# A change to a kernel

A Trainium2 kernel in raw Bass. Each change is traced through the code before it is run; then its result is given, and at the end why.

## The inputs

From the reference program:

~~~python
kernel_name = 'mk_xattn_ffn_d4_seqx_r4_22c72f'
~~~

The reference program's inputs, by name, type and shape:

~~~text
x: float32 [8, 256, 256]
ctx_768: float32 [8, 256, 192]
mask_BxS2_bf1: bool [8, 256]
L0_xattn_Wq: float32 [256, 256]
L0_xattn_Wk: float32 [192, 256]
L0_xattn_Wv: float32 [192, 256]
L0_xattn_Wo: float32 [256, 256]
L0_ffn_Wr: float32 [256, 8]
L0_ffn_W1: float32 [8, 256, 1024]
L0_ffn_W2: float32 [8, 1024, 256]
L1_xattn_Wv: float32 [128, 256]
L1_xattn_bv: float32 [128]
L1_xattn_Wt: float32 [128, 192]
L1_xattn_bt: float32 [128]
L1_ffn_wqkv: float32 [2, 256, 1536]
L1_ffn_q_scale: float32 [2, 64]
L1_ffn_k_scale: float32 [2, 64]
L1_ffn_wo: float32 [2, 512, 256]
L1_ffn_ln_g: float32 [2, 256]
L1_ffn_ln_b: float32 [2, 256]
L1_ffn_w1: float32 [2, 256, 1364]
L1_ffn_b1: float32 [2, 1364]
L1_ffn_w2: float32 [2, 682, 256]
L1_ffn_b2: float32 [2, 256]
L2_xattn_Wq: float32 [256, 256]
L2_xattn_bq: float32 [256]
L2_xattn_Wk: float32 [192, 256]
L2_xattn_bk: float32 [256]
L2_xattn_Wv: float32 [192, 256]
L2_xattn_bv: float32 [256]
L2_xattn_Wo: float32 [256, 256]
L2_xattn_bo: float32 [256]
L2_xattn_scale: float32 [1]
L2_ffn_Wg: float32 [256, 8]
L2_ffn_W1: float32 [8, 256, 1024]
L2_ffn_b1: float32 [8, 1024]
L2_ffn_W2: float32 [8, 1024, 256]
L2_ffn_b2: float32 [8, 256]
L2_ffn_Ws1: float32 [256, 1024]
L2_ffn_bs1: float32 [1024]
L2_ffn_Ws2: float32 [1024, 256]
L2_ffn_bs2: float32 [256]
L3_xattn_Wq: float32 [256, 256]
L3_xattn_Wk: float32 [192, 256]
L3_xattn_Wv: float32 [192, 256]
L3_xattn_Wo: float32 [256, 256]
L3_xattn_bo: float32 [256]
L3_ffn_router_weight: float32 [16, 256]
L3_ffn_router_bias: float32 [16]
L3_ffn_w_gate: float32 [16, 128, 256]
L3_ffn_w_up: float32 [16, 128, 256]
L3_ffn_w_down: float32 [16, 256, 128]
~~~

## The kernel

This version passes the check below. Parts that the changes do not touch are left out, as marked.

~~~python
from contextlib import ExitStack
import numpy as np
import concourse.bass as bass
from concourse import mybir
F32 = mybir.dt.float32
BF16 = mybir.dt.bfloat16
F32R = mybir.dt.float32r
U8, U32, I32 = mybir.dt.uint8, mybir.dt.uint32, mybir.dt.int32
ALU = mybir.AluOpType
ACT = mybir.ActivationFunctionType
AX_X = mybir.AxisListType.X
ds = bass.ds
P = 128
B, S, D = 8, 256, 256
T = B * S
NT = T // P
KD = D // P
DC = 192
KC = [P, DC - P]
GROUP = 512
NG = T // GROUP
TPG = GROUP // P
EPS = 1e-5
HUGE = 1e30
HEADS, HD, SLOT = 16, 16, 32
E, FF = 8, 1024
FC = FF // P
CAP = int(1.25 * T / E)
SLOT_ROWS = -(-(2 * T // P + E - 1) // 8) * 8 * P
E3, I3, NGRP3, TOPG3, TOPK3, SCALED3 = 16, 128, 4, 2, 4, 2.5
HSIM = 128
DEPTH, LH, LD, WIN = 2, 8, 64, 128
INNER = LH * LD
HID = int(D * 4 * 2 / 3)
HC_FF = -(-HID // P)
HPAD = HC_FF * P
QK_SCALE = 8.0
SIGNALS = """dve_step dve_pair pool_step variance powered normed turned xT_put kept mask_step ctx_staged qk_proj
qk_put v_proj v_put scored max_put max_turned q_topped scored_T exped weighed summed o_normed o_turned o_put y_done
# ... lines 40 to 46 stand in the diff
quarter3_back output_weights_in local_weights_in affine_in keys_sent queries_sent rows_set key_weights_in query_weights_in mask_in first_context_in context_in first_x_in x_in ident_in first_keys_in second_keys_in third_keys_in even_queries_in odd_queries_in lower_max_in
upper_max_in lower_max_sent upper_max_sent router_in tile_in""".split()
START = 8
class Signal:
    def __init__(self, sem, base):
        self.sem, self.base = sem, base
    def __call__(self, n):
        return self.sem, self.base + n
    def spent(self, n):
        self.base += n
class Steps:
    def __init__(self, count, i=0, per=0):
        self.count, self.at, self.n = count, i * per, 0
# ... lines 60 to 62 left out
    def settle(self, eng):
        eng.wait_ge(*self.count(self.at + self.n))
# ... lines 65 to 67 left out
class Core:
    def __init__(self, nc, ctx, dram):
        self.nc, self.ctx, self.dram, self.counts, self.tensors = nc, ctx, dram, {}, 0
# ... lines 71 to 74 left out
        self.xT = self.sb("xn_T", [P, KD, T])
# ... lines 76 to 80 left out
        self.ones = self.sb("ones", [P, P])
        self.half = self.sb("pow_half", [P, 2, P])
        self.zero = self.sb("zero", [P, 1, D])
        self.ps = ctx.enter_context(nc.psum_tensor("ps", [P, 8, 512], F32))
    def sb(self, name, shape, dt=F32, ctx=None):
        self.tensors += 1
        return (ctx or self.ctx).enter_context(self.nc.sbuf_tensor(f"{name}_{self.tensors}", shape, dt))
    def sig(self, name):
        return self.counts[name]
    def keep_busy(self, n, bank, wide=3):
        for _ in range(n):
            self.nc.tensor.matmul(self.ps[:, bank, 0:wide * P], self.ones[:],
                                  self.ones[:].unsqueeze(1).to_broadcast([P, wide, P]), start=True, stop=True)
def load_phase(c):
    nc, set_up = c.nc, c.sig("set_up")
    with nc.Block() as block:
# ... lines 97 to 110 left out
        def _(pool):
            raise_signals(pool, 3)
            nc.gpsimd.memset(c.ones[:], 1.0).then_inc(set_up.sem, 1)
# ... lines 114 to 146 left out
def norm_phase(c, transposed=True, fetch=None, router=None):
    nc, ctx = c.nc, ExitStack()
# ... lines 149 to 153 left out
    with ctx:
        def sb(name, shape):
            return c.sb("ln_" + name, shape, ctx=ctx)
# ... lines 157 to 160 left out
        def _(dve):
            step = Steps(stepped)
            for lo, hi in NORM_GROUPS:
                st, at = c.stats[:, lo:hi], (slice(None), slice(lo, hi))
# ... lines 165 to 169 left out
            for n, (lo, hi) in enumerate(NORM_GROUPS):
                dve.wait_ge(*powered(n + 1))
                for t in range(lo, hi):
                    nc.vector.tensor_scalar(c.xn[:, t], c.x[:, t], moments.mean[:, t:t + 1], rstd[:, t:t + 1],
                                            ALU.subtract, ALU.mult).then_inc(normed.sem, 1)
# ... lines 175 to 185 left out
        if transposed:
            @block.tensor
            def _(pe):
                def find_logits(t):
                    wr, n, bank = router
# ... lines 191 to 215 left out
            def _(act):
                for t in range(NT):
                    act.wait_ge(*turned(t + 1))
                    nc.scalar.copy(c.xT[:, :, t * P:(t + 1) * P],
                                   c.ps[:, t % RING, 0:D].rearrange("p (k t) -> p k t", k=KD)).then_inc(put.sem, 1)
    stepped.spent(count[0])
    for sgn, n in ((variance, len(NORM_GROUPS)), (powered, len(NORM_GROUPS)), (normed, NT)):
        sgn.spent(n)
    if transposed:
        turned.spent(NT)
# ... lines 226 to 232 stand in the diff
    raised, raised_put, first_set, first_made = c.sig("stats_raised"), c.sig("raised_put"), c.sig("first_set"), c.sig(
        "first_made")
    normed, turned, put = c.sig("normed"), c.sig("turned"), c.sig("xT_put")
    RING, H = 4, D // 2
    S_BANK, R_BANK, F_BANK = 5, 6, 5
    count = [0]
    with ctx:
        def sb(name, shape):
            return c.sb("sn_" + name, shape, ctx=ctx)
        half, var = sb("half", [P, 2, NT, 2]), sb("var", [P, NT])
# ... lines 243 to 247 left out
        def _(dve):
# ... lines 249 to 255 left out
            at = (slice(None), slice(None))
# ... lines 257 to 262 left out
            for n, (lo, hi) in enumerate(NORM_GROUPS):
                dve.wait_ge(*raised(n + 1))
                raise_bank = c.ps[:, R_BANK + n, 0:2 * NT].rearrange("p (a t) -> p a t", a=2)
                nc.vector.tensor_copy(up[:, :, lo:hi], raise_bank[:, :, lo:hi]).then_inc(raised_put.sem, 1)
                dve.wait_ge(*raised_put(n + 1))
                for t in range(lo, hi):
                    nc.vector.tensor_scalar(zn[:, t, 0:H], z[:, t, 0:H], mr[:, 0, t:t + 1], mr[:, 1, t:t + 1],
                                            ALU.subtract, ALU.mult)
                    nc.vector.tensor_scalar(zn[:, t, H:D], z[:, t, H:D], up[:, 0, t:t + 1], up[:, 1, t:t + 1],
                                            ALU.subtract, ALU.mult).then_inc(normed.sem, 1)
            nc.vector.scalar_tensor_tensor(
                first[:].unsqueeze(2), mr[0:1, 0].rearrange("p (b t) -> p b t", t=2)[:, :, 0:1], -1.0,
                mr[0:1, 1].rearrange("p (b t) -> p b t", t=2)[:, :, 0:1], ALU.mult, ALU.mult).then_inc(first_set.sem, 1)
        @block.gpsimd
        def _(pool):
            for n, (lo, hi) in enumerate(NORM_GROUPS):
# ... lines 279 to 284 stand in the diff
            fetch(sp)
        @block.tensor
        def _(pe):
            down, wrap_down = c.eye[:, P - 1:2 * P - 1], c.eye[96:P, 2 * P - 1:3 * P - 1]
            raise_, wrap_up = c.eye[:, P + 1:2 * P + 1], c.eye[0:32, 1:P + 1]
            c.keep_busy(3, 4)
            pe.wait_ge(*halves(1))
# ... lines 292 to 296 left out
            rows = mr[:].rearrange("p a (b t) -> p a b t", t=2)
# ... lines 298 to 305 left out
            for t in range(NT):
# ... lines 307 to 309 left out
                for k in range(KD):
                    ins = nc.tensor.transpose(c.ps[:, t % RING, k * P:(k + 1) * P], zn[:, t, k * P:(k + 1) * P],
                                              c.ident[:])
                ins.then_inc(turned.sem, 1)
                c.keep_busy(1, 4, 1)
            pe.wait_ge(*first_set(1))
            nc.tensor.matmul(c.ps[:, F_BANK, 0:B], c.ones[0:1, :], first[:], start=True, stop=True
# ... lines 317 to 322 stand in the diff
            for t in range(NT):
                act.wait_ge(*turned(t + 1))
                put_half(c.xT[:, 0, t * P:(t + 1) * P], c.ps[:, t % RING, 0:P], 0)
                n = P - t % 2
                put_half(c.xT[:, 1, t * P + 1:t * P + 1 + n], c.ps[:, t % RING, P:P + n], 1).then_inc(put.sem, 1)
            act.wait_ge(*first_made(1))
            put_half(c.xT[:, 1].rearrange("p (b s) -> p b s", s=S)[:, :, 0], c.ps[:, F_BANK, 0:B], 1)
    stepped.spent(count[0])
    for sgn, n in ((halves, 1), (shifted, 1), (variance, len(NORM_GROUPS)), (powered, len(NORM_GROUPS)),
# ... lines 332 to 334 left out
def xattn_phase(c, tag, masked=False, scale=0.25, biased=False, scale_in=False):
    nc, ctx, dram = c.nc, ExitStack(), c.dram
# ... lines 337 to 340 left out
    (loaded, mstep, k_proj, k_put, k_rest, q_proj, q_put, q_rest, stepped, variance, powered, normed, turned, x_put, v_proj, v_put, scored, max_put, max_turned, topped, scored_T, exped, weighed, o_put, o_turned, inverted, o_normed, on_turned, on_put, y_done, y_added, bias_added) = (
        c.sig(n) for n in names)
# ... lines 343 to 347 left out
    PAIRS, HALF, CH, HPCH, SLOTS = HEADS // 2, HEADS // 2, 4, 4, 8
# ... lines 349 to 351 left out
    consts_set = c.sig("consts_set")
    count = [0]
    ROWS_M = 3 * HD + masked
    MAX_AT = ROWS_M
    ROWS_S = ROWS_M + 1
    K_LOADS = 6 + 2 * masked
    with ctx:
        def sb(name, shape, dt=F32):
            return c.sb("xa_" + name, shape, dt, ctx)
        wq, wk, wv, wo = (sb(n, [P, KD, D]) for n in ("wq", "wk", "wv", "wo"))
# ... lines 362 to 373 left out
        ot, on, onT = sb("ot", [P, 2, CH, S]), sb("on", [P, 2, D]), sb("onT", [P, KD, S])
# ... lines 375 to 378 left out
        x_in, any_key, rows_masked, scaled = [c.sig("first_x_in"), c.sig("x_in")], c.sig("any_key"), c.sig(
# ... lines 380 to 385 left out
        S_BANK, M_BANK, O_BANK, Y_BANK, W_BANK = 0, 3, 5, 6, 7
        @block.gpsimd
        def _(pool):
            if masked:
                nc.gpsimd.memset(consts[:, 1], 1.0)
            nc.gpsimd.memset(consts[:, 0], -1.0).then_inc(consts_set.sem, 1)
            nc.gpsimd.memset(mx[:], 0.0)
            nc.gpsimd.memset(va[:], 1.0).then_inc(mstep.sem, 1)
            if masked:
# ... lines 395 to 397 left out
                pool.wait_ge(*any_key(1))
                nc.gpsimd.tensor_tensor(
                    mbias[:].rearrange("p (b s) -> p b s", b=B), mask[:].rearrange("p (b s) -> p b s", b=B),
                    anyk[0:1].unsqueeze(2).to_broadcast([1, B, S]), ALU.mult).then_inc(rows_masked.sem, 1)
# ... lines 402 to 405 left out
            if biased:
                pool.wait_ge(*loaded(16 * n_loads))
                for b in range(B):
                    pool.wait_ge(*normed(b + 1))
                    xb = c.x[:, 2 * b:2 * b + 2]
                    nc.gpsimd.tensor_tensor(xb, xb, bo[:].to_broadcast([P, 2, D]), ALU.add).then_inc(bias_added.sem, 1)
                pool.wait_ge(*bias_added(B))
# ... lines 413 to 417 left out
        def _(sp):
            sp.dma_start(wk[:], dram[tag + "wk"]).then_inc(kw_in.sem, 16)
            if masked:
                sp.dma_start(mask8[:], dram["mask"].partition_broadcast(P)).then_inc(mask_in.sem, 16)
# ... lines 422 to 427 left out
            if scale_in:
                sp.dma_start(qcol[:], dram[tag + "qcol"]).then_inc(qw_in.sem, 16)
                sp.dma_start(qscale[:], dram[tag + "scale"].partition_broadcast(P)).then_inc(qw_in.sem, 16)
# ... lines 431 to 433 left out
            sp.dma_start(wv[:], dram[tag + "wv"]).then_inc(loaded.sem, 16)
            if biased:
                sp.dma_start(bo[:], dram[tag + "bo"].partition_broadcast(P)).then_inc(loaded.sem, 16)
# ... lines 437 to 444 left out
            def stack_keys(b):
# ... lines 446 to 449 left out
                for j in range(2):
                    for n, part in enumerate((0, 0, 1)):
                        at = 64 * j + HD * n
                        sp.dma_start(ks[at:at + HD, b % K_BUFS].bitcast(F32), parts[part, j]
                                     ).then_inc(k_in[b % 3].sem, 16)
                    if masked:
                        at = 64 * j + 3 * HD
# ... lines 457 to 459 left out
            def stack_queries(b):
# ... lines 461 to 464 left out
                for j in range(2):
                    for n, part in enumerate((0, 1, 0)):
                        at = 64 * j + HD * n
# ... lines 468 to 475 left out
            sp.dma_start(wo[:], dram[tag + "wo"]).then_inc(loaded.sem, 16)
# ... lines 477 to 485 left out
            if masked:
                clear = SLOT_ROWS // P // B
                rows = dram["rows_in"][0:SLOT_ROWS].rearrange("(a p) d -> p a d", p=P)
# ... lines 489 to 499 left out
        def _(pe):
# ... lines 501 to 513 left out
            def project_keys(b):
# ... lines 515 to 523 left out
                ins.then_inc(k_proj.sem, 1)
            def project_queries(b):
# ... lines 526 to 530 left out
                ins.then_inc(q_proj.sem, 1)
            def project_values(b):
# ... lines 533 to 536 left out
                for kt in range(2):
                    at = b * S + kt * P
# ... lines 539 to 556 left out
            def step(b, k):
                for n in (2 * k, 2 * k + 1):
# ... lines 559 to 563 left out
                    if b >= 0:
                        if n % HALF == 0:
                            pe.wait_ge(*max_in[n // HALF](32 * b + 32))
# ... lines 567 to 689 left out
        def _(act):
            bank = c.ps[:, W_BANK].rearrange("p (c t) -> p c t", c=KD)
# ... lines 692 to 724 left out
            def top_queries(b, half):
                act.wait_ge(*max_sent[half](16 * b + 16))
                for j in range(2):
                    at = 64 * j + MAX_AT
# ... lines 729 to 747 left out
            for j in range(2):
                at = 64 * j + MAX_AT
# ... lines 750 to 805 left out
        def _(dve):
            bank = c.ps[:, W_BANK].rearrange("p (c t) -> p c t", c=KD)
            chain = Steps(stepped)
            def find_moments(n):
# ... lines 810 to 815 left out
                st, at = c.stats[:, lo:hi], (slice(None), slice(lo, hi))
# ... lines 817 to 929 left out
    for sgn in (variance, powered):
# ... lines 931 to 938 left out
        for sgn in (mask_in, ident_in, *ctx_in, *x_in):
# ... lines 940 to 942 left out
    for sgn in (k_sent, q_sent):
# ... lines 944 to 950 left out
    for sgn, n in ((k_proj, 1), (k_put, 1), (k_rest, 1), (q_proj, 1), (q_put, 1), (q_rest, 1),
                   (normed, 1), (turned, 1), (x_put, 1), (v_proj, 1), (v_put, 1), (scored, HEADS),
                   (max_put, HEADS), (max_turned, 2), (topped, 2), (scored_T, HEADS), (exped, HEADS), (weighed, CH),
                   (o_put, CH), (o_turned, 2), (inverted, 2), (o_normed, 2), (on_turned, 1), (on_put, 1), (y_done, 1),
                   (y_added, 1)):
        sgn.spent(B * n)
def rank_rule(nc, dve, step, v, gt, eq, tri, rank):
    shape = [P, v.shape[1], v.shape[2], v.shape[2]]
# ... lines 959 to 965 left out
    nc, ctx = c.nc, ExitStack()
    loaded, made, step_s = c.sig("weights_in"), c.sig("logits"), c.sig("dve_step")
    shifted, exped, chosen, counted = c.sig("shifted"), c.sig("exped"), c.sig("chosen"), c.sig("counted")
    with ctx:
        def sb(name, shape):
            return c.sb("ro_" + name, shape, F32, ctx)
# ... lines 972 to 976 left out
        before, run = sb("before", [P, 2, NT, E]), sb("run", [P, NT, E])
        kept, spare, place = sb("kept", [P, NT]), sb("spare", [P, NT]), sb("place", [P, 2, NT])
        total, over = sb("total", [P, E]), sb("over", [P, E, NT - 1])
        n_tiles, first, less = sb("n_tiles", [P, E]), sb("first", [P, E]), sb("less", [P, E, E])
# ... lines 981 to 990 left out
        norm_phase(c, fetch=fetch, router=(wr[:], E, 6))
# ... lines 992 to 1086 left out
    for sgn in (shifted, exped, chosen, counted):
# ... lines 1088 to 1092 left out
        self.c, self.w1, self.w2, self.b1 = c, w1, w2, b1
        self.b2 = c.sb("sh_b2", [1, D], ctx=ctx)
        self.h = c.sb("sh_h", [P, FC, GROUP], ctx=ctx)
        self.w_in = c.sig("shared_in")
        self.h_done, self.h_put, self.y_done, self.y_added = (c.sig("sh_" + n) for n in ("h_done", "h_put", "y_done",
                                                                                        "y_added"))
    def fetch(self, sp):
        for dst, name in ((self.w1, "w1s"), (self.w2, "w2s"), (self.b1, "b1s"), (self.b2[:], "b2s")):
# ... lines 1101 to 1110 left out
    def fall(self, pe, g):
        nc, c = self.c.nc, self.c
        pe.wait_ge(*self.h_put(FC * g + FC))
        pe.wait_ge(*self.y_added(TPG * g))
        for tt in range(TPG):
            out = c.ps[:, 2 + tt, 0:D]
            nc.tensor.matmul(out, c.ones[0:1, :], self.b2[:], start=True, stop=False)
            for f in range(FC):
                ins = nc.tensor.matmul(out, self.h[:, f, tt * P:(tt + 1) * P], self.w2[:, f], start=False,
                                       stop=(f == FC - 1))
            ins.then_inc(self.y_done.sem, 1)
# ... lines 1122 to 1129 left out
        for tt in range(TPG):
# ... lines 1131 to 1136 left out
    def spent(self):
        self.w_in.spent(64)
        self.h_done.spent(FC * NG)
        self.h_put.spent(FC * NG)
        self.y_done.spent(TPG * NG)
        self.y_added.spent(TPG * NG)
def expert_phases(c, tag):
    nc, ctx, first = c.nc, ExitStack(), tag == "L0f_"
    top = 1 if first else 2
    tiles = tile_count(top)
# ... lines 1147 to 1149 left out
    w_in, h_done, h_put = [c.sig("even_expert_in"), c.sig("odd_expert_in")], c.sig("h_done"), c.sig("h_put")
    y_done, y_put, summed = c.sig("y_done"), c.sig("y_put"), c.sig("y_added")
# ... lines 1152 to 1159 left out
        w1 = c.sb("ex_w1", [P, 2, KD, FF], ctx=ctx)
        w2 = c.sb("ex_w2", [P, 2, FC, D], ctx=ctx)
        b1 = c.sb("ex_b1", [P, 2, FC], ctx=ctx)
        b2 = c.sb("ex_b2", [P, 2, D], ctx=ctx)
# ... lines 1164 to 1179 left out
        rows = c.sb("ex_rows", [P, tiles, D], ctx=ctx)
        stage, xT, h = (c.sb("ex_" + n, s, ctx=ctx) for n, s in (("stage", [P, D]), ("xT", [P, KD, P]),
                                                               ("h", [P, FC, P])))
# ... lines 1183 to 1186 left out
        def experts(eng, body, after=None, pairs=(0, E // 2)):
# ... lines 1188 to 1355 left out
    shape = [P, NT * NGRP3, per, per]
# ... lines 1357 to 1381 left out
    HALF = NT // 2
    shape = [P, HALF, n, n]
    for half in range(2):
        at = slice(half * HALF, (half + 1) * HALF)
# ... lines 1386 to 1404 left out
        def sb(name, shape):
            return c.sb("gr_" + name, shape, F32, ctx)
        n, per = E3, E3 // NGRP3
        self.wr, self.cw = sb("wr", [P, KD, n]), sb("cw", [P, NT, n])
        self.tri4, self.tri16, self.bias = sb("tri4", [P, per, per]), sb("tri16", [P, n, n]), sb("bias", [P, 1, n])
        self.score, self.choice, self.hot = (sb(m, [P, NT, n]) for m in ("score", "choice", "hot"))
        self.gt, self.eq, self.rank = sb("gt", [P, NT, n, n]), sb("eq", [P, NT, n, n]), sb("rank", [P, NT, n])
        self.gs, self.grank, self.s = sb("gs", [P, NT, NGRP3]), sb("grank", [P, NT, NGRP3]), sb("s", [P, NT])
def grouped_layer(c):
    nc, ctx = c.nc, ExitStack()
    loaded, made, step_s = c.sig("weights_in"), c.sig("logits"), c.sig("dve_step")
    scored, lead_put, rest_put = c.sig("exped"), c.sig("x_lead_put"), c.sig("x_rest_put")
    w_in = [c.sig("even_expert_in"), c.sig("odd_expert_in")]
    w_lead, w_rest, h_done, gated = c.sig("w_lead_put"), c.sig("w_rest_put"), c.sig("h_done"), c.sig("gated")
    h_put, h_lead, h_rest = c.sig("h_put"), c.sig("h_lead_put"), c.sig("h_rest_put")
    y_done, y_added, joined = c.sig("y_done"), c.sig("y_added"), c.sig("x_joined")
    UP = KD * I3
# ... lines 1422 to 1424 left out
    with ctx:
        q = GroupedRouter(c, ctx)
        xh, xl = (c.sb("ge_" + n, [P, KD, T], F32R, ctx) for n in ("xh", "xl"))
# ... lines 1428 to 1430 left out
        hh, hl = (c.sb("ge_" + n, [P, 2, GROUP], F32R, ctx) for n in ("hh", "hl"))
# ... lines 1432 to 1439 left out
        norm_phase(c, fetch=fetch, router=(q.wr[:], E3, LG_BANK))
# ... lines 1441 to 1501 left out
            def lead(e, par, pair):
                act.wait_ge(*w_in[par](16 * pair + 16))
                if not (isinstance(e, int) and e == 0):
                    act.wait_ge(*y_done((e - 1) * NG * TPG))
                nc.scalar.copy(wh[:, par], w[:, par]).then_inc(w_lead.sem, 1)
# ... lines 1507 to 1536 left out
        def _(pool):
# ... lines 1538 to 1542 left out
            def rest(e, par):
                pool.wait_ge(*w_lead(e + 1))
                nc.gpsimd.tensor_tensor(wl[:, par], w[:, par], wh[:, par].bitcast(F32), ALU.subtract
                                        ).then_inc(w_rest.sem, 1)
# ... lines 1547 to 1609 left out
    for sgn in w_in:
        sgn.spent(16 * E3 // 2)
    for sgn in (w_lead, w_rest):
        sgn.spent(E3)
    for sgn in (h_done, gated, h_put, h_lead, h_rest):
# ... lines 1615 to 1617 left out
def similarity_phase(c):
    nc, ctx = c.nc, ExitStack()
    loaded, projected = c.sig("weights_in"), c.sig("qk_proj")
    squared, summed, rooted, inverted, spread = (c.sig(n) for n in ("squared", "sq_summed", "rooted", "inverted",
                                                                    "spread"))
    dotted, added, step_s = c.sig("y_done"), c.sig("y_added"), c.sig("dve_step")
    H = B // 2
    count = [0]
    with ctx:
        def sb(name, shape):
            return c.sb("si_" + name, shape, F32, ctx)
# ... lines 1629 to 1632 left out
        def fetch(sp):
            sp.dma_start(w[:], c.dram["L1x_w"]).then_inc(loaded.sem, 16)
            sp.dma_start(b[:], c.dram["L1x_b"]).then_inc(loaded.sem, 16)
        norm_phase(c, fetch=fetch)
# ... lines 1637 to 1639 left out
        def _(pe):
            def project(s):
                bank = c.ps[:, s % 2, :]
                pe.wait_ge(*squared(s - 1))
                cols = slice(s * S, (s + 1) * S)
# ... lines 1645 to 1682 left out
        def _(act):
            act.wait_ge(*loaded(32))
            for s in range(B):
                act.wait_ge(*projected(s + 1))
                act.wait_ge(*summed(s - 1))
                for side in range(2):
                    part = c.ps[:, s % 2, side * S:(side + 1) * S]
                    nc.scalar.activation(vt[:, s, side], part, ACT.Identity, bias=b[:, side:side + 1])
                    ins = nc.scalar.activation(sq[:, s % 2, side * S:(side + 1) * S], part, ACT.Square,
                                               bias=b[:, side:side + 1])
# ... lines 1693 to 1708 left out
        def _(dve):
            step = Steps(step_s)
            for s in range(B):
                if s % H == 0:
                    half = s // H
                    at = slice(half * H, (half + 1) * H)
# ... lines 1715 to 1734 left out
    for sgn in (rooted, inverted):
        sgn.spent(2)
    for sgn in (projected, squared, summed, spread, dotted, added):
        sgn.spent(B)
def local_projections(c, d, z, qT, kT, v, t1, t2, wqkv, w_in, fetch):
    nc, ctx, dram = c.nc, ExitStack(), c.dram
# ... lines 1741 to 1745 left out
    HALF = LD // 2
    with ctx:
        def sb(name, shape):
            return c.sb("lp_" + name, shape, F32, ctx)
# ... lines 1750 to 1881 left out
        def _(dve):
# ... lines 1883 to 1894 left out
            with dve.Fori(0, B) as i:
                step = Steps(step_s, i, 4)
                for tt in range(2):
# ... lines 1898 to 1904 left out
                    nc.vector.tensor_tensor(
                        t1[:, tt].rearrange("p a (h d) -> p (a h) d", d=LD),
                        c.ps[:, 3 * tt:3 * tt + 2, :].rearrange("p a (h d) -> p (a h) d", d=LD),
                        rn[:, tt].unsqueeze(2).to_broadcast([P, 2 * LH, LD]), ALU.mult).then_inc(lengthed.sem, 1)
# ... lines 1909 to 1916 left out
    for sgn, n in ((z_staged, 1), (h_turned, 1), (h_put, 1), (qkv_done, 2), (squared, 2), (v_put, 2), (summed, 2),
                   (rooted, 2), (lengthed, 2), (q_rot, 2), (k_rot, 2), (qk_turned, 4), (qk_put, 4)):
        sgn.spent(B * n)
def local_weighing(c, d, z, zstats, qT, kT, v, wo, mask, w, w_in):
    nc, ctx, dram = c.nc, ExitStack(), c.dram
# ... lines 1922 to 1924 left out
     weighed, o_put, y_done, added) = (c.sig(n) for n in names)
    HC = INNER // P
    AHEAD = 4
    with ctx:
        def sb(name, shape, dt=F32):
            return c.sb("lw_" + name, shape, dt, ctx)
# ... lines 1931 to 1944 left out
        def _(sp):
            sp.dma_start(w[:], dram["L1f_w1"][d]).then_inc(w_in.sem, 16)
        @block.gpsimd
        def _(pool):
            with pool.Fori(0, B) as i:
                for hc in range(HC):
                    pool.wait_ge(*scored(LH * (i - 1) + 2 * hc + 2))
                    nc.gpsimd.tensor_copy(qst[:, hc], qT[:, hc, ds(i * S, S)])
                    nc.gpsimd.tensor_copy(kst[:, hc], kT[:, hc, ds(i * S, S)]).then_inc(q_staged.sem, 1)
                pool.wait_ge(*weighed(LH // 2 * i))
                nc.gpsimd.tensor_copy(vst[:], v[:, ds(2 * i, 2)]).then_inc(v_staged.sem, 1)
# ... lines 1956 to 1958 left out
        def _(pe):
            c.keep_busy(2, 0)
            pe.wait_ge(*pair_s(2))
            def score(i, h):
# ... lines 1963 to 1965 left out
                bank = c.ps[:, 1 + h % AHEAD, :]
# ... lines 1967 to 1978 left out
            def weigh(i, hc):
                pe.wait_ge(*p_put(LH * i + 2 * hc + 2))
                if hc == 0:
                    pe.wait_ge(*v_staged(i + 1))
                    pe.wait_ge(*o_put(2 * i))
                    pe.wait_ge(*added(2 * i))
# ... lines 1985 to 1992 left out
            def output(i):
# ... lines 1994 to 1998 left out
                ins.then_inc(y_done.sem, 1)
# ... lines 2000 to 2021 left out
        def _(act):
            def weights(i, h):
                act.wait_ge(*negated(LH * i + h + 1))
                act.wait_ge(*p_turned(LH * i + h + 1 - AHEAD))
                for n, (lo, hi) in enumerate(SPLIT):
                    ins = nc.scalar.activation(pr[:, h % AHEAD, lo:hi], c.ps[:, 1 + h % AHEAD, lo:hi], ACT.Exp,
                                               bias=nm[:, h, n:n + 1], accum_out=rs[:, h, n:n + 1])
                ins.then_inc(exped.sem, 1)
            def put(i, h):
                act.wait_ge(*p_turned(LH * i + h + 1))
                act.wait_ge(*weighed(LH // 2 * i + h // 2))
                nc.scalar.copy(pT[:, h % 2], c.ps[:, 7 * (1 - h % 2), 0:3 * WIN]).then_inc(p_put.sem, 1)
            def put_o(i, n):
                act.wait_ge(*weighed(LH // 2 * i + 2 * n + 2))
                act.wait_ge(*y_done(i))
# ... lines 2037 to 2058 left out
        def _(dve):
            dve.wait_ge(*loaded(32))
# ... lines 2061 to 2083 left out
            def sequence(i, more):
# ... lines 2085 to 2089 left out
                dve.wait_ge(*y_done(i + 1))
                for qt in range(2):
                    zt = z[:, ds(2 * i + qt, 1)].squeeze(1)
                    nc.vector.tensor_tensor(zt, zt, c.ps[:, 5, qt * D:(qt + 1) * D], ALU.add).then_inc(added.sem, 1)
                for qt in range(2):
                    dve.wait_ge(*added(2 * i + qt + 1))
# ... lines 2096 to 2112 left out
def local_attention(c, d, z, zstats, w, w_in):
    with ExitStack() as ctx:
        qT, kT = (c.sb("la_" + n, [P, INNER // P, T], ctx=ctx) for n in ("qT", "kT"))
        v = c.sb("la_v", [P, NT, INNER], ctx=ctx)
        wo, mask = c.sb("la_wo", [P, INNER // P, D], ctx=ctx), c.sb("la_mask", [P, 3 * WIN], ctx=ctx)
        def fetch(sp):
            sp.dma_start(wo[:], c.dram["L1f_wo"][d]).then_inc(c.sig("output_weights_in").sem, 16)
# ... lines 2120 to 2122 left out
        w_in.spent(16)
        local_weighing(c, d, z, zstats, qT, kT, v, wo, mask, w, w_in)
def local_ff(c, d, z, zstats, w1, w1_in, last):
    nc, ctx, dram = c.nc, ExitStack(), c.dram
    loaded, affine_in, joined = c.sig("weights_in"), c.sig("affine_in"), c.sig("x_joined")
    h_done, gated, h_put = c.sig("h_done"), c.sig("gated"), c.sig("h_put")
    y_done, added = c.sig("y_done"), c.sig("y_added")
    with ctx:
# ... lines 2131 to 2153 stand in the diff
            with eng.Fori(0, NG // 2 - 1) as i:
                for s in range(2):
                    group(2 * i + s, s, True)
            for g in range(NG - 2, NG):
                group(g, g % 2, g + 1 < NG)
        @block.tensor
# ... lines 2160 to 2193 stand in the diff
        def _(act):
            def lead_x(g):
                cols = slice(g * GROUP, (g + 1) * GROUP)
                nc.scalar.copy(xh[:, :, cols], c.xT[:, :, cols]).then_inc(x_lead.sem, 1)
            def group(g, s, more):
                for f in range(NH):
# ... lines 2200 to 2214 stand in the diff
                lead_x(g)
            groups(act, group)
# ... lines 2217 to 2237 stand in the diff
        def _(dve):
# ... lines 2239 to 2253 stand in the diff
                    nc.vector.tensor_tensor(zt, zt, c.ps[:, 4 + tt, 0:D], ALU.add).then_inc(added.sem, 1)
                if last:
# ... lines 2256 to 2265 stand in the diff
            groups(dve, group)
        if not last:
            @block.sync
            def _(sp):
                sp.wait_ge(*w_rest(NH))
# ... lines 2271 to 2284 stand in the diff
    with ExitStack() as ctx:
        w = c.sb("lo_w", [P, KD, 3 * INNER], ctx=ctx)
        assert 2 * HPAD == 3 * INNER
        w_in, zstats = c.sig("local_weights_in"), c.sb("lo_stats", [P, NT, 2, 2, 3], ctx=ctx)
        def fetch(sp):
            sp.dma_start(w[:], c.dram["L1f_wqkv"][0]).then_inc(w_in.sem, 16)
        norm_phase(c, transposed=False, fetch=fetch)
        for d in range(DEPTH):
            local_attention(c, d, c.xn, zstats, w, w_in)
            local_ff(c, d, c.xn, zstats, w, w_in, last=(d == DEPTH - 1))
def _more_layouts(a, o):
    f4 = np.float32
# ... lines 2297 to 2307 left out
    o["L2f_w1s"], o["L2f_w2s"] = _chunked(a["L2_ffn_Ws1"]), _chunked(a["L2_ffn_Ws2"])
    o["L2f_b1s"], o["L2f_b2s"] = a["L2_ffn_bs1"].reshape(FC, P).T, a["L2_ffn_bs2"][None]
    o["tile_edges"] = (P * np.arange(1, NT, dtype=f4))[None]
    o["own_row"] = (SLOT_ROWS + np.arange(T, dtype=f4)).reshape(NT, P).T
    o["L3f_wr"] = _chunked(a["L3_ffn_router_weight"].T)
    o["L3f_bias"] = a["L3_ffn_router_bias"].reshape(1, 1, E3)
    gu = [a["L3_ffn_w_" + n].swapaxes(1, 2).reshape(E3, KD, P, I3).swapaxes(1, 2).reshape(E3, P, KD * I3)
          for n in ("gate", "up")]
# ... lines 2316 to 2329 stand in the diff
    q, k = np.arange(P)[:, None], np.arange(P)[None]
    off = lambda seen: np.where(seen, 0.0, -HUGE).astype(f4)
    o["window"] = np.concatenate([off(k <= q), off(k >= q), off(k <= q)], 1)
def _rope():
    f4 = np.float32
    half = np.arange(0, LD, 2, dtype=f4)
    t = np.arange(S, dtype=f4)
    freqs = t[:, None] * (f4(1.0) / f4(10000.0) ** (half / f4(LD)))[None]
# ... lines 2338 to 2363 left out
def _chunked(a, rows=P):
    n = -(-a.shape[0] // rows)
    out = np.zeros((n * rows,) + a.shape[1:], a.dtype)
    out[:a.shape[0]] = a
    return out.reshape((n, rows) + a.shape[1:]).swapaxes(0, 1)
def _layouts(inp):
    f4 = np.float32
# ... lines 2371 to 2406 left out
~~~

## The check

Each version is built for the chip and then run in the instruction-level simulator with its race detector on. The run must end, and the outputs must be finite and agree with the reference within bounds. A version can fail by a data race, a semaphore race, a deadlock, NaN or inf, wrong values, a read of memory that it has not written, or a refusal by the build. The simulator fills memory that was never written with NaN and refuses most reads of bytes that still belong to an earlier tile. The race detector takes semaphore waits and drains, with what follows from them, as order. Queue order serves between TensorE's matmuls and transposes, except in the row-tile case below; on another engine it does not order a compute instruction's write after an earlier compute instruction's read, whatever the distance. It also counts as data races, when nothing orders them, two engines on one PSUM bank and 32-partition quadrant, reads included; two matmuls from different row tiles of one tiling mode into one bank and quadrant; and two Pool instructions in which different Q7 cores both read or both write the same 16 partitions, the cores being counted from each operand's start partition. A wait on an engine's compute instruction covers its earlier compute instructions. Most reads of SBUF or PSUM bytes last written under another tensor's name are refused, padding included.

## Change 1, to the kernel above

~~~diff
--- before.py
+++ after.py
@@ -40,7 +40,7 @@
 y_added logits logitsT_put shifted chosen counted h_done h_put gated expert_used squared sq_summed rooted z_staged
 h_turned qkv_done lengthed q_rotated k_rotated qk_turned max_negated p_turned p_put inverted set_up
 q_rest_put k_rest_put spread y_put q_staged v_staged p_normed x_lead_put
-x_rest_put w_lead_put w_rest_put h_lead_put h_rest_put k_proj k_put q_proj q_put consts_set any_key mask_rows_set wq_scaled on_turned on_put bias_added halves_joined halves_shifted stats_raised raised_put first_set
+x_rest_put first_x_rest_put w_lead_put w_rest_put h_lead_put h_rest_put k_proj k_put q_proj q_put consts_set any_key mask_rows_set wq_scaled on_turned on_put bias_added halves_joined halves_shifted stats_raised raised_put first_set
 first_made x_joined sh_h_done sh_h_put sh_y_done sh_y_added""".split()
 DMA_SIGNALS = """loaded weights_in even_expert_in odd_expert_in shifted_in stored shared_in
 rows_sent scratch_zeroed even_part_in odd_part_in tile_stored quarter0_back quarter1_back quarter2_back
@@ -226,7 +226,7 @@
         put.spent(NT)
     if router:
         router_in.spent(16)
-def shifted_norm_phase(c, z, zstats, w_in, affine, fetch):
+def shifted_norm_phase(c, z, zstats, w_in, affine, fetch, lead, rest):
     nc, ctx = c.nc, ExitStack()
     stepped, halves, shifted = c.sig("dve_step"), c.sig("halves_joined"), c.sig("halves_shifted")
     variance, powered = c.sig("variance"), c.sig("powered")
@@ -279,6 +279,7 @@
                 pool.wait_ge(*variance(n + 1))
                 nc.gpsimd.tensor_tensor(mr[:, 1, lo:hi], var[:, lo:hi], c.half[:, 1, lo:hi], ALU.pow
                                         ).then_inc(powered.sem, 1)
+            rest(pool)
             pool.wait_ge(*powered(len(NORM_GROUPS)))
         @block.sync
         def _(sp):
@@ -317,6 +318,7 @@
                              ).then_inc(first_made.sem, 1)
         @block.scalar
         def _(act):
+            lead(act)
             act.wait_ge(*w_in(16))
             def put_half(dst, src, k):
                 return nc.scalar.activation(dst, src, ACT.Identity, scale=affine[:, 0, k:k + 1], bias=affine[:, 1, k:k + 1])
@@ -2131,23 +2133,42 @@
         def sb(name, shape):
             return c.sb("lf_" + name, shape, F32, ctx)
         w2 = sb("w2", [P, HC_FF, D])
-        b1, b2, affine = sb("b1", [P, 2, HC_FF]), sb("b2", [1, D]), sb("affine", [P, 2, KD])
+        b1, b2, affine = sb("b1", [P, 2, HC_FF]), sb("b2", [P, D]), sb("affine", [P, 2, KD])
         def fetch(sp):
             sp.dma_start(affine[:], dram["L1f_affine"][d]).then_inc(affine_in.sem, 16)
-            for dst, name in ((b1, "b1"), (w2, "w2"), (b2, "b2")):
+            for dst, name in ((b1, "b1"), (w2, "w2")):
                 sp.dma_start(dst[:], dram["L1f_" + name][d]).then_inc(loaded.sem, 16)
-        shifted_norm_phase(c, z, zstats, affine_in, affine, fetch)
-        affine_in.spent(16)
-        NH = HC_FF
-        gs, h = sb("gs", [P, 2, GROUP]), sb("h", [P, 2, GROUP])
-        (xh, xl), (w1h, w1l), (w2h, w2l), (hh, hl) = (
-            [c.sb(f"lf_{n}_{part}", shape, F32R, ctx) for part in ("lead", "less")] for n, shape in (
-                ("x", [P, KD, T]), ("w1", [P, KD, 2 * HPAD]), ("w2", [P, NH, D]), ("h", [P, NH + 1, GROUP])))
+            sp.dma_start(b2[:], dram["L1f_b2"][d].partition_broadcast(P)).then_inc(loaded.sem, 16)
+        NH, HALF, PAIRED = HC_FF, P // 2, (HC_FF - 1) * 2 * P
         x_lead, x_rest, w_lead, w_rest, h_lead, h_rest = (c.sig(n) for n in (
             "x_lead_put", "x_rest_put", "w_lead_put", "w_rest_put", "h_lead_put", "h_rest_put"))
+        w1h, w1l = [c.sb("lf_w1_" + part, [P, KD, PAIRED + P], F32R, ctx) for part in ("lead", "less")]
+        bias_in, first_rest = c.sig("bias_added"), c.sig("first_x_rest_put")
+        def chunk_of(w, f):
+            if f == NH - 1:
+                return w[:, :, PAIRED:PAIRED + P]
+            return w[:, :, 0:PAIRED].rearrange("p k (a n) -> p k a n", a=2)[:, :, :, f * P:(f + 1) * P]
+        def lead_w(act):
+            act.wait_ge(*w1_in(16))
+            for f in range(NH):
+                nc.scalar.copy(chunk_of(w1h, f), chunk_of(w1, f)).then_inc(w_lead.sem, 1)
+        def rest_w(pool):
+            for f in range(NH):
+                pool.wait_ge(*w_lead(f + 1))
+                nc.gpsimd.tensor_tensor(chunk_of(w1l, f), chunk_of(w1, f), chunk_of(w1h, f).bitcast(F32), ALU.subtract
+                                        ).then_inc(w_rest.sem, 1)
+            pool.wait_ge(*w_rest(NH))
+        shifted_norm_phase(c, z, zstats, affine_in, affine, fetch, lead_w, rest_w)
+        affine_in.spent(16)
+        gs, h = sb("gs", [P, 2, GROUP]), sb("h", [P, 2, GROUP])
+        (xh, xl), (w2h, w2l), (hh, hl) = (
+            [c.sb(f"lf_{n}_{part}", shape, F32R, ctx) for part in ("lead", "less")] for n, shape in (
+                ("x", [P, KD, T]), ("w2", [P, NH, D]), ("h", [P, NH + 1, GROUP])))
         block = ctx.enter_context(nc.Block(no_gpsimd_drain=True))
-        def chunk_of(w, f):
-            return w.rearrange("p k (a n) -> p k a n", a=2)[:, :, :, f * P:(f + 1) * P]
+        def bank(f, side):
+            return 2 * (f % 2) + (side if f < NH - 1 else 0)
+        def rows_of(f, side):
+            return slice(0, P) if f < NH - 1 else slice(side * HALF, (side + 1) * HALF)
         def slot(s, f):
             return f if f or not s else NH
         def groups(eng, group):
@@ -2160,34 +2181,37 @@
         def _(pe):
             def rise(g, s, f):
                 pe.wait_ge(*h_put(NH * g + f - 1))
-                pe.wait_ge(*w_rest(f + 1))
                 if f == 0:
-                    pe.wait_ge(*x_rest(g + 1))
-                for side in range(2):
+                    pe.wait_ge(*(first_rest(1) if isinstance(g, int) and g == 0 else x_rest(g)))
+                for side in range(2 if f < NH - 1 else 1):
+                    at = (side * (NH - 1) + f) * P if f < NH - 1 else PAIRED
                     for a, (wp, xp) in enumerate(((w1h, xh), (w1h, xl), (w1l, xh))):
                         for k in range(KD):
-                            at = side * HPAD + f * P
-                            ins = nc.tensor.matmul(c.ps[:, 2 * (f % 2) + side, :], wp[:, k, at:at + P],
+                            ins = nc.tensor.matmul(c.ps[:, bank(f, side), :], wp[:, k, at:at + P],
                                                    xp[:, k, ds(g * GROUP, GROUP)], start=(a == 0 and k == 0),
                                                    stop=(a == 2 and k == KD - 1))
                 ins.then_inc(h_done.sem, 1)
+            def fall(g, s, f):
+                pe.wait_ge(*h_rest(NH * g + f + 1))
+                if f == 0:
+                    pe.wait_ge(*added(TPG * g))
+                part = rows_of(f, 0)
+                for tt in range(TPG):
+                    rows = slice(tt * P, (tt + 1) * P)
+                    for a, (hp, wp) in enumerate(((hh, w2h), (hl, w2h), (hh, w2l))):
+                        ins = nc.tensor.matmul(c.ps[:, 4 + tt, 0:D], hp[part, slot(s, f), rows], wp[part, f],
+                                               start=(f == 0 and a == 0), stop=(f == NH - 1 and a == 2))
+                    if f == NH - 1:
+                        ins.then_inc(y_done.sem, 1)
             def group(g, s, more):
                 for f in range(1, NH):
                     rise(g, s, f)
                 if more:
                     rise(g + 1, 1 - s, 0)
                 pe.wait_ge(*w_rest(NH + 1))
-                pe.wait_ge(*h_rest(NH * g + NH))
-                pe.wait_ge(*added(TPG * g))
-                for tt in range(TPG):
-                    rows = slice(tt * P, (tt + 1) * P)
-                    nc.tensor.matmul(c.ps[:, 4 + tt, 0:D], c.ones[0:1, :], b2[:], start=True, stop=False)
-                    for f in range(NH):
-                        for a, (hp, wp) in enumerate(((hh, w2h), (hl, w2h), (hh, w2l))):
-                            ins = nc.tensor.matmul(c.ps[:, 4 + tt, 0:D], hp[:, slot(s, f), rows], wp[:, f], start=False,
-                                                   stop=(f == NH - 1 and a == 2))
-                    ins.then_inc(y_done.sem, 1)
-            c.keep_busy(8, 4)
+                for f in range(NH):
+                    fall(g, s, f)
+            c.keep_busy(3, 4)
             rise(0, 0, 0)
             groups(pe, group)
         @block.scalar
@@ -2200,15 +2224,13 @@
                     n = NH * g + f
                     act.wait_ge(*h_done(n + 1))
                     act.wait_ge(*h_put(n - 1))
-                    nc.scalar.activation(gs[:, f % 2], c.ps[:, 2 * (f % 2) + 1, :], ACT.Gelu,
-                                         bias=b1[:, 1, f:f + 1]).then_inc(gated.sem, 1)
+                    part, gate = rows_of(f, 0), rows_of(f, 1)
+                    nc.scalar.activation(gs[part, f % 2], c.ps[gate, bank(f, 1), :], ACT.Gelu,
+                                         bias=b1[gate, 1, f:f + 1]).then_inc(gated.sem, 1)
                     act.wait_ge(*h_put(n + 1))
                     act.wait_ge(*y_done(TPG * (g if f else g - 1)))
-                    nc.scalar.copy(hh[:, slot(s, f)], h[:, f % 2]).then_inc(h_lead.sem, 1)
+                    nc.scalar.copy(hh[part, slot(s, f)], h[part, f % 2]).then_inc(h_lead.sem, 1)
             lead_x(0)
-            act.wait_ge(*w1_in(16))
-            for f in range(NH):
-                nc.scalar.copy(chunk_of(w1h[:], f), chunk_of(w1[:], f)).then_inc(w_lead.sem, 1)
             act.wait_ge(*loaded(48))
             nc.scalar.copy(w2h[:], w2[:]).then_inc(w_lead.sem, 1)
             for g in range(1, NG):
@@ -2217,21 +2239,29 @@
         @block.gpsimd
         def _(pool):
             def group(g, s, more):
+                tiles = ds(g * TPG, TPG)
                 for f in range(NH):
+                    part = rows_of(f, 0)
                     pool.wait_ge(*h_lead(NH * g + f + 1))
-                    nc.gpsimd.tensor_tensor(hl[:, slot(s, f)], h[:, f % 2], hh[:, slot(s, f)].bitcast(F32), ALU.subtract
-                                            ).then_inc(h_rest.sem, 1)
-                    if last and f == 1:
-                        tiles = ds(g * TPG, TPG)
+                    nc.gpsimd.tensor_tensor(hl[part, slot(s, f)], h[part, f % 2], hh[part, slot(s, f)].bitcast(F32),
+                                            ALU.subtract).then_inc(h_rest.sem, 1)
+                    if f == 1:
+                        nc.gpsimd.tensor_tensor(z[:, tiles], z[:, tiles],
+                                                b2[:].unsqueeze(1).to_broadcast([P, TPG, D]), ALU.add
+                                                ).then_inc(bias_in.sem, 1)
+                    if last and f == 3:
+                        pool.wait_ge(*bias_in(g + 1))
                         nc.gpsimd.tensor_tensor(c.x[:, tiles], c.x[:, tiles], z[:, tiles], ALU.add
                                                 ).then_inc(joined.sem, 1)
-            for g in range(NG):
+            for g in range(1, NG):
                 cols = slice(g * GROUP, (g + 1) * GROUP)
                 pool.wait_ge(*x_lead(g + 1))
                 nc.gpsimd.tensor_tensor(xl[:, :, cols], c.xT[:, :, cols], xh[:, :, cols].bitcast(F32), ALU.subtract
                                         ).then_inc(x_rest.sem, 1)
+            pool.wait_ge(*loaded(48))
             groups(pool, group)
             pool.wait_ge(*h_rest(NH * NG))
+            pool.wait_ge(*bias_in(NG))
             if last:
                 pool.wait_ge(*joined(NG))
         @block.vector
@@ -2239,15 +2269,15 @@
             def multiply(g, s, f):
                 dve.wait_ge(*gated(NH * g + f + 1))
                 dve.wait_ge(*h_rest(NH * g + f - 1))
-                nc.vector.scalar_tensor_tensor(h[:, f % 2], c.ps[:, 2 * (f % 2), :], b1[:, 0, f:f + 1], gs[:, f % 2],
-                                               ALU.add, ALU.mult).then_inc(h_put.sem, 1)
+                part = rows_of(f, 0)
+                nc.vector.scalar_tensor_tensor(h[part, f % 2], c.ps[part, bank(f, 0), :], b1[part, 0, f:f + 1],
+                                               gs[part, f % 2], ALU.add, ALU.mult).then_inc(h_put.sem, 1)
             def group(g, s, more):
                 for f in range(1, NH):
                     multiply(g, s, f)
                 if more:
                     multiply(g + 1, 1 - s, 0)
-                if last:
-                    dve.wait_ge(*joined(g + 1))
+                dve.wait_ge(*(joined if last else bias_in)(g + 1))
                 for tt in range(TPG):
                     dve.wait_ge(*y_done(TPG * g + tt + 1))
                     zt = (c.x if last else z)[:, ds(g * TPG + tt, 1)].squeeze(1)
@@ -2256,10 +2286,9 @@
                     dve.wait_ge(*added(TPG * g + TPG))
                     for tt in range(TPG):
                         tile_stats(c, g * TPG + tt)
-            for f in range(NH):
-                dve.wait_ge(*w_lead(f + 1))
-                nc.vector.tensor_tensor(chunk_of(w1l[:], f), chunk_of(w1[:], f), chunk_of(w1h[:], f).bitcast(F32),
-                                        ALU.subtract).then_inc(w_rest.sem, 1)
+            dve.wait_ge(*x_lead(1))
+            nc.vector.tensor_tensor(xl[:, :, 0:GROUP], c.xT[:, :, 0:GROUP], xh[:, :, 0:GROUP].bitcast(F32), ALU.subtract
+                                    ).then_inc(first_rest.sem, 1)
             dve.wait_ge(*w_lead(NH + 1))
             nc.vector.tensor_tensor(w2l[:], w2[:], w2h[:].bitcast(F32), ALU.subtract).then_inc(w_rest.sem, 1)
             multiply(0, 0, 0)
@@ -2271,14 +2300,16 @@
                 sp.dma_start(w1[:], dram["L1f_wqkv"][d + 1]).then_inc(c.sig("local_weights_in").sem, 16)
     w1_in.spent(16)
     loaded.spent(48)
-    for sgn in (x_lead, x_rest):
-        sgn.spent(NG)
+    x_lead.spent(NG)
+    first_rest.spent(1)
+    x_rest.spent(NG - 1)
     for sgn in (w_lead, w_rest):
         sgn.spent(NH + 1)
     for sgn in (h_done, gated, h_put, h_lead, h_rest):
         sgn.spent(NH * NG)
     y_done.spent(NT)
     added.spent(NT)
+    bias_in.spent(NG)
     if last:
         joined.spent(NG)
 def local_transformer(c):
@@ -2316,14 +2347,21 @@
     o["L3f_w"] = np.concatenate(gu + [a["L3_ffn_w_down"].swapaxes(1, 2)], 2)
     o["L1x_w"] = np.stack([_chunked(a["L1_xattn_Wv"].T), _chunked(a["L1_xattn_Wt"].T)], 1)
     o["L1x_b"] = np.stack([a["L1_xattn_bv"], a["L1_xattn_bt"]], 1)
-    w1 = np.zeros((DEPTH, D, 2, HPAD), f4)
-    w1[..., 0:HID] = a["L1_ffn_w1"].reshape(DEPTH, D, 2, HID)
-    for name, w in (("wqkv", a["L1_ffn_wqkv"]), ("wo", a["L1_ffn_wo"]), ("w1", w1.reshape(DEPTH, D, 2 * HPAD)),
+    w1, full, half = np.zeros((DEPTH, D, 2 * HPAD), f4), HPAD - P, P // 2
+    for side in range(2):
+        cols = a["L1_ffn_w1"].reshape(DEPTH, D, 2, HID)[:, :, side]
+        w1[..., side * full:(side + 1) * full] = cols[..., 0:full]
+        w1[..., 2 * full + side * half:2 * full + side * half + HID - full] = cols[..., full:]
+    for name, w in (("wqkv", a["L1_ffn_wqkv"]), ("wo", a["L1_ffn_wo"]), ("w1", w1),
                     ("w2", a["L1_ffn_w2"])):
         o["L1f_" + name] = np.stack([_chunked(m) for m in w])
     o["L1f_gain"] = np.stack([a["L1_ffn_q_scale"], a["L1_ffn_k_scale"]], 1)[:, None]
-    b1 = a["L1_ffn_b1"].reshape(DEPTH, 2, HID)
-    o["L1f_b1"] = np.stack([np.stack([_chunked(b[s]) for s in range(2)], 1) for b in b1])
+    b1 = np.zeros((DEPTH, P, 2, HC_FF), f4)
+    for side in range(2):
+        b = a["L1_ffn_b1"].reshape(DEPTH, 2, HID)[:, side]
+        b1[:, :, side, 0:HC_FF - 1] = b[:, 0:full].reshape(DEPTH, HC_FF - 1, P).transpose(0, 2, 1)
+        b1[:, side * half:side * half + HID - full, side, HC_FF - 1] = b[:, full:]
+    o["L1f_b1"] = b1
     o["L1f_b2"] = a["L1_ffn_b2"][:, None]
     o["L1f_affine"] = np.stack([a["L1_ffn_ln_g"], a["L1_ffn_ln_b"]], 1).reshape(DEPTH, 2, KD, P).transpose(0, 3, 1, 2)
     o["rope"] = _rope()
~~~

### Trace

1. Inventory, in diff order.
- SIGNALS gains `first_x_rest_put`.
- `shifted_norm_phase` takes `lead` and `rest`; `rest(pool)` follows the `powered` loop and `lead(act)` opens the ACT body.
- `local_ff`: `b2` becomes `[P, D]`, loaded by `partition_broadcast`. `w1h`/`w1l` shrink to `[P, KD, 1408]` and are allocated before the norm. `chunk_of` is rewritten; `bank` and `rows_of` are new.
- PE: `rise` uses one bank for the last chunk and drops its `w_rest` wait. `fall` accumulates chunk by chunk in banks 4 to 7, and the ones×b2 matmul is gone.
- ACT, Pool and DVE use `part`. Pool adds b2 into `z` (`bias_in`). DVE makes the first `xl`.
- Spends and the host layouts of w1 and b1 change.

2. Sizes. HID = 682, HC_FF = 6, HPAD = 768, so `full` = 640, `half` = 64, HID − full = 42 and PAIRED = 5·2·128 = 1280. The host puts side s at columns 640s..640s+639, and the tail at 1280+64s for 42 columns. `rise` reads `(side*5+f)*P`: side 1, f = 0 gives 640; f = 4 gives 1152; f = 5 gives 1280..1407. `chunk_of` splits 0:1280 into two runs of 640 and takes f·128, the same columns. Layout and code agree, and columns 1408..1535 of w1 are never copied.

3. Last chunk: does the packed half compute value times gelu(gate)? Bank(5, either side) = 2. PSUM rows 0..63 are values and rows 64..127 gates. ACT reads `c.ps[64:128, 2]` with `b1[64:128, 1, 5]`, and the host fills `b1[:, 64:106, 1, 5]`. Output is `gs[0:64, 1]`. DVE reads rows 0..63 of bank 2, `b1[0:64, 0, 5]` and `gs[0:64, 1]`, all starting at partition 0. Rows 42..63 have zero weights and bias, so h is 0 there, and w2 rows past 682 are zero from `_chunked`. Only rows 0..63 of h, hh, hl slot 5 are written, and `fall` reads `hp[0:64]`, `wp[0:64]`. No unwritten byte is touched.

4. PSUM order. Can `rise` hit a bank still being read? `rise(g, s, 5)` waits `h_put(6g+4)`, so f = 3, the last user of banks 2 and 3, is finished. `rise(g+1, ., 0)` waits `h_put(6g+5)`, so f = 4 is done with banks 0 and 1. `rise(g+1, ., 1)` waits `h_put(6g+6)`, so f = 5 is done with bank 2. ACT's gate read precedes DVE's through `gated`, so their shared bank never collides.

5. `fall`. Each tt has its own bank 4+tt; start is at f = 0, a = 0 and stop at f = 5, a = 2. The Trainium skill's PSUM page says a start matmul clears bits for the whole bank in its quadrants; only one group lives in each bank, and `rise` stays in banks 0..3, so interleaving chunks over tt is harmless. The K = 64 matmuls all begin at row 0 and the rest use all rows, so no two row tiles at different positions of one mode meet in a bank. `added(TPG*g)` before f = 0 covers DVE's reads of group g−1. `keep_busy(3, 4)` writes bank 4 earlier on the same queue.

6. Could the waits cycle? PE for group g: rises 1..5, rise (g+1, 0), falls 0..5. ACT's hh copy for f ≥ 1 waits `y_done(4g)`, given by falls of g−1, which PE issues before rise(g, 1). For (g+1, 0) it waits `y_done(4g)`, also past, and slot 6 or 0 alternates. DVE multiplies (g, 1..5), (g+1, 0), then waits `bias_in(g+1)` or `joined(g+1)`. Pool raises those at f = 1 and f = 3 of group g, needing `h_lead(6g+2)` and `h_lead(6g+4)`, from earlier multiplies. For g = 3, `more` is false and DVE waits for 4. No cycle.

7. First trip. `rise(0,0,0)` waits `first_rest(1)`; DVE raises it after `x_lead(1)`, which ACT raises first in the block. Pool makes xl for g = 1..3, so `x_rest(g)` counts 1, 2, 3 and the spend NG − 1 fits. The prologue is the only call with g int 0 and f = 0; inside the loop `g+1` is at least 1.

8. Dropped `w_rest(f+1)` wait: who orders w1l before PE? `rest_w` runs in the norm's block; Pool waits `w_lead(f+1)` for each chunk and ends with `pool.wait_ge(*w_rest(NH))` before the block closes. PE's read is in the next block, so Pool's own wait supplies completion even without a Pool drain. SP's overwrite of w1 waits `w_rest(NH)`, which covers both readers. w1 itself is guarded by `act.wait_ge(*w1_in(16))`; `w_in.spent(16)` in `local_attention` precedes the w1 load, so 16 names that load. DVE adds the seventh `w_rest`, and PE's wait for NH+1 remains.

9. b2. `loaded` still totals 48: b1, w2, b2. Pool now waits `loaded(48)` before `groups`. Does `[1, D]` under `partition_broadcast(P)` fit `[P, D]`? Builder behaviour is not shown; the (1, 1, E3) router bias beside a `[P, 1, n]` tile suggests the leading 1 becomes P. This stays a small doubt.

10. z. Pool adds b2 to four tiles at f = 1. When last, `pool.wait_ge(*bias_in(g+1))` separates the add from the read by `joined`, and DVE adds the product to `c.x` after `joined`. Otherwise DVE waits `bias_in(g+1)` before touching z. The sum is x + z + b2 + product, as before. Pool's 64-row operands begin at partition 0, so each core keeps its partitions. Pool's closing `bias_in(NG)` covers the last add.

11. Hazards on hh and hl: ACT's rewrite follows `y_done`, whose increment sits on the last matmul of each tt; Pool's hl follows `h_lead`. `fall` waits `h_rest(6g+f+1)`, which implies hh. Space: w1h and w1l drop 1 KiB each; holding them over the norm coincides with the later x, w2 and h copies being absent, which are larger than zn's 16 KiB.

12. Weighing. No place fails. The riskiest access is PE's unwaited read of `w1l`, closed by `pool.wait_ge(*w_rest(NH))` before the block ends; the next is the shape of the b2 broadcast. The forecast is a pass.

Verdict before the run: it passes the check (chance of passing: 83 in 100).

### Result

The version passed the check. It also gave the right result on a Trainium2 chip.

## Why change 1 passed

A near version failed with a semaphore race:

~~~text
SemaphoreRace: Pool (I-7618) increments semaphore 160:x_rest_put from 9 to 10 and is not ordered after PE (I-6839)'s wait for it >= 9, which can be met by DVE (I-7688) (incremented it to 9) and also by this update: on hardware the wait may pass after either.
~~~

From that version to this one:

~~~diff
--- before.py
+++ after.py
@@ -41,5 +41,5 @@
 h_turned qkv_done lengthed q_rotated k_rotated qk_turned max_negated p_turned p_put inverted set_up
 q_rest_put k_rest_put spread y_put q_staged v_staged p_normed x_lead_put
-x_rest_put w_lead_put w_rest_put h_lead_put h_rest_put k_proj k_put q_proj q_put consts_set any_key mask_rows_set wq_scaled on_turned on_put bias_added halves_joined halves_shifted stats_raised raised_put first_set
+x_rest_put first_x_rest_put w_lead_put w_rest_put h_lead_put h_rest_put k_proj k_put q_proj q_put consts_set any_key mask_rows_set wq_scaled on_turned on_put bias_added halves_joined halves_shifted stats_raised raised_put first_set
 first_made x_joined sh_h_done sh_h_put sh_y_done sh_y_added""".split()
 DMA_SIGNALS = """loaded weights_in even_expert_in odd_expert_in shifted_in stored shared_in
@@ -2144,5 +2144,5 @@
             "x_lead_put", "x_rest_put", "w_lead_put", "w_rest_put", "h_lead_put", "h_rest_put"))
         w1h, w1l = [c.sb("lf_w1_" + part, [P, KD, PAIRED + P], F32R, ctx) for part in ("lead", "less")]
-        bias_in, step_s = c.sig("bias_added"), c.sig("pool_step")
+        bias_in, first_rest = c.sig("bias_added"), c.sig("first_x_rest_put")
         def chunk_of(w, f):
             if f == NH - 1:
@@ -2183,5 +2183,5 @@
                 pe.wait_ge(*h_put(NH * g + f - 1))
                 if f == 0:
-                    pe.wait_ge(*x_rest(g + 1))
+                    pe.wait_ge(*(first_rest(1) if isinstance(g, int) and g == 0 else x_rest(g)))
                 for side in range(2 if f < NH - 1 else 1):
                     at = (side * (NH - 1) + f) * P if f < NH - 1 else PAIRED
@@ -2289,5 +2289,5 @@
             dve.wait_ge(*x_lead(1))
             nc.vector.tensor_tensor(xl[:, :, 0:GROUP], c.xT[:, :, 0:GROUP], xh[:, :, 0:GROUP].bitcast(F32), ALU.subtract
-                                    ).then_inc(x_rest.sem, 1)
+                                    ).then_inc(first_rest.sem, 1)
             dve.wait_ge(*w_lead(NH + 1))
             nc.vector.tensor_tensor(w2l[:], w2[:], w2h[:].bitcast(F32), ALU.subtract).then_inc(w_rest.sem, 1)
@@ -2301,6 +2301,7 @@
     w1_in.spent(16)
     loaded.spent(48)
-    for sgn in (x_lead, x_rest):
-        sgn.spent(NG)
+    x_lead.spent(NG)
+    first_rest.spent(1)
+    x_rest.spent(NG - 1)
     for sgn in (w_lead, w_rest):
         sgn.spent(NH + 1)
~~~

The easiest place to break was the first `xl` group. It now comes from DVE while Pool makes groups 1 to 3, so one consumer, PE, waits on two producers.

The near version let both raise `x_rest`. Its base is 8, so PE's `x_rest(g + 1)` for group 0 waits for >= 9. The message names DVE (I-7688) as the increment to 9 and Pool (I-7618) as the one from 9 to 10, unordered after PE (I-6839)'s wait. Nothing orders Pool's write of group 1 (after `x_lead(2)`) against DVE's of group 0, so a Pool increment could meet the wait before columns 0 to 511 of `xl` exist.

This version gives DVE `first_rest` and PE `first_rest(1) if isinstance(g, int) and g == 0 else x_rest(g)`. Each semaphore then has one raiser within `local_ff`: one DVE increment on `first_rest`, Pool's three on `x_rest`, spent as 1 and NG − 1 = 3.

The deciding rule, that a wait must not be met by different unordered increments, comes from the message.

`w_rest` is still raised by Pool six times and by DVE once, but Pool's `pool.wait_ge(*w_rest(NH))` ends in the earlier block, before DVE's increment.

The trace in hindsight. The forecast was right. Step 7 came nearest to the deciding place: it checked that DVE raises `first_rest`, that Pool's `x_rest` counts 1, 2, 3, and that the spend is NG − 1. It did not ask why the two signals are separate, so the semaphore race was never tested. Step 8 likewise settles `w_rest` by completion, without asking whether its two raisers are ordered.



Step 9 rested on a guess about `partition_broadcast` of the b2 row, and step 11 on an unsummed space argument. The pass settles both doubts for this build, and the chip run gave the right result. The near version on a chip: not run.

To carry over. When one of several tiles raised on a semaphore is moved to another engine, check whether the waits on that count can be met by either engine's increments, and give the moved tile its own semaphore if nothing orders an increment that a wait does not count after that wait or after the increments it counts.
